# Normalised autocorrelation aggregation gated by a LoRA feed-forward, with residual add

A Trainium2 kernel in Tile, and a series of changes to it. Each change is traced through the code, then its result is given.

The 4096 rows are taken in eight macros of 512, each made of four 128-row tiles. For a macro, `corr_steps` normalises the rows on VectorE and GpSimd, writes each twice to a DRAM scratch tile, folds and transposes them, and forms power spectra and correlations by TensorE matmuls against cosine and sine tables. VectorE then picks the top lags, and ScalarE and VectorE turn their values into softmax weights. `ffn_steps` runs the LoRA feed-forward into the `zf` tiles, gathers six rolled copies of each row by indirect DMA, and `down` adds the gated result to `x`. `run` interleaves the feed-forward of macro `m` with the correlation of macro `m + 1`; the framework's dependency tracking and the slots of each tag order everything.

## The reference

~~~python
import numpy as np
import jax
import jax.numpy as jnp
def _softmax(x, axis=-1):
    return jax.nn.softmax(x, axis=axis)
def _gelu(x):
    return jax.nn.gelu(x, approximate=True)
def _silu(x):
    return jax.nn.silu(x)
def _sigmoid(x):
    return jax.nn.sigmoid(x)
def _layernorm(x, axis=-1, eps=1e-05):
    m = jnp.mean(x, axis=axis, keepdims=True)
    v = jnp.var(x, axis=axis, keepdims=True)
    return (x - m) / jnp.sqrt(v + eps)
def _scatter_add(tgt, idx, src, axis=0):
    return tgt.at[idx].add(src)
def _segment_sum(src, seg, n):
    return jax.ops.segment_sum(src, seg, n)
kernel_name = 'mk_recurrent_d1_jaxref_r4_987214'
def setup_inputs(seed: int=0):
    np.random.seed(seed)
    _w = jnp.asarray
    def _L0_attn_setup():
        import jax, jax.numpy as jnp
        import numpy as np
        import math
        FACTOR = 1
        key = jax.random.key(seed)
        x = jax.random.normal(key, (8, 128, 1024), dtype=jnp.float32)
        return {'x': x}
    _L0_attn_in = _L0_attn_setup()
    def _L0_ffn_setup():
        import jax, jax.numpy as jnp
        import numpy as np
        LORA_SCALING = 1.0 / 2.0
        def _qlora_linear(x, wq, A, B):
            w = jnp.tile(wq, (1, 4))
            base = x @ w.T
            lora = x @ A.T @ B.T
            return base + lora * LORA_SCALING
        key = jax.random.key(seed)
        ks = jax.random.split(key, 10)
        d, h, r = (1024, 2752, 2)
        return {'x': jax.random.normal(ks[0], (16, 1, d), dtype=jnp.float32), 'w1q': jax.random.normal(ks[1], (h, d // 4), dtype=jnp.float32) * 0.02, 'a1': jax.random.normal(ks[2], (r, d), dtype=jnp.float32) * 0.02, 'b1': jax.random.normal(ks[3], (h, r), dtype=jnp.float32) * 0.02, 'w3q': jax.random.normal(ks[4], (h, d // 4), dtype=jnp.float32) * 0.02, 'a3': jax.random.normal(ks[5], (r, d), dtype=jnp.float32) * 0.02, 'b3': jax.random.normal(ks[6], (h, r), dtype=jnp.float32) * 0.02, 'w2q': jax.random.normal(ks[7], (d, h // 4), dtype=jnp.float32) * 0.02, 'a2': jax.random.normal(ks[8], (r, h), dtype=jnp.float32) * 0.02, 'b2': jax.random.normal(ks[9], (d, r), dtype=jnp.float32) * 0.02}
    _L0_ffn_in = _L0_ffn_setup()
    _d = {'L0_attn_x': _L0_attn_in['x'], 'L0_ffn_w1q': _L0_ffn_in['w1q'], 'L0_ffn_a1': _L0_ffn_in['a1'], 'L0_ffn_b1': _L0_ffn_in['b1'], 'L0_ffn_w3q': _L0_ffn_in['w3q'], 'L0_ffn_a3': _L0_ffn_in['a3'], 'L0_ffn_b3': _L0_ffn_in['b3'], 'L0_ffn_w2q': _L0_ffn_in['w2q'], 'L0_ffn_a2': _L0_ffn_in['a2'], 'L0_ffn_b2': _L0_ffn_in['b2']}
    _x0 = _d['L0_attn_x']
    _d['L0_attn_x'] = jax.random.normal(jax.random.fold_in(jax.random.key(seed), 1), (2, 2048, 1024), dtype=_x0.dtype)
    del _x0
    return _d
def reference(L0_attn_x, L0_ffn_w1q, L0_ffn_a1, L0_ffn_b1, L0_ffn_w3q, L0_ffn_a3, L0_ffn_b3, L0_ffn_w2q, L0_ffn_a2, L0_ffn_b2):
    def _L0_attn_ref(x):
        import jax, jax.numpy as jnp
        import numpy as np
        import math
        FACTOR = 1
        B, C, L = x.shape
        xh = x[:, None]
        f = jnp.fft.rfft(xh, axis=-1)
        corr = jnp.fft.irfft(f * jnp.conj(f), n=L, axis=-1)
        top_k = int(FACTOR * math.log(L))
        weights, delay = jax.lax.top_k(corr, top_k)
        tmp_corr = jax.nn.softmax(weights, axis=-1)
        init_index = jnp.arange(L)
        idx = (init_index[None, None, None, None, :] + delay[..., None]) % L
        pattern = jnp.take_along_axis(xh[:, :, :, None, :], idx, axis=-1)
        delays_agg = jnp.sum(pattern * tmp_corr[..., None], axis=-2)
        return delays_agg[:, 0]
    def _L0_ffn_ref(x, w1q, a1, b1, w3q, a3, b3, w2q, a2, b2):
        import jax, jax.numpy as jnp
        import numpy as np
        LORA_SCALING = 1.0 / 2.0
        def _qlora_linear(x, wq, A, B):
            w = jnp.tile(wq, (1, 4))
            base = x @ w.T
            lora = x @ A.T @ B.T
            return base + lora * LORA_SCALING
        gate = jax.nn.silu(_qlora_linear(x, w1q, a1, b1))
        up = _qlora_linear(x, w3q, a3, b3)
        return _qlora_linear(gate * up, w2q, a2, b2)
    x = L0_attn_x
    xn = _layernorm(x, axis=-1)
    s = _L0_attn_ref(xn)
    g = _silu(_L0_ffn_ref(xn, L0_ffn_w1q, L0_ffn_a1, L0_ffn_b1, L0_ffn_w3q, L0_ffn_a3, L0_ffn_b3, L0_ffn_w2q, L0_ffn_a2, L0_ffn_b2))
    x = x + s * g
    return x
_drawn_inputs = setup_inputs
def setup_inputs(seed=0):
    import zlib
    import numpy as np
    out = dict(_drawn_inputs(seed))
    spreads = {}
    factors = {'L0_ffn_a1': 8.0,
     'L0_ffn_b1': 8.0,
     'L0_ffn_a3': 8.0,
     'L0_ffn_b3': 8.0,
     'L0_ffn_a2': 8.0,
     'L0_ffn_b2': 8.0}
    for name, (base, spread) in spreads.items():
        noise = np.random.default_rng([zlib.crc32(name.encode()), seed]).standard_normal(out[name].shape)
        drawn = base * np.exp(spread * noise) if base else spread * noise
        out[name] = jnp.asarray(drawn.astype(out[name].dtype))
    for name, factor in factors.items():
        out[name] = (out[name] * factor).astype(out[name].dtype)
    return out
~~~

## The kernel

This version passes the check below.

~~~python
from contextlib import ExitStack
import concourse.bass as bass
import concourse.tile as tile
from concourse import mybir
from concourse._compat import with_exitstack
from concourse.masks import make_identity
F32 = mybir.dt.float32
U32 = mybir.dt.uint32
I32 = mybir.dt.int32
AF = mybir.ActivationFunctionType
ALU = mybir.AluOpType
L = 1024
H = 2752
Q1 = L // 4
Q2 = H // 4
TOP = 6
EPS = 1e-5
P = 128
RT = 4
NR = RT * P
NC = 6
HS = [P] * 5 + [Q2 - 5 * P]
@with_exitstack
def block_kernel(ctx: ExitStack, tc: tile.TileContext, x, w1t, w3t, w2t, a13, b13, a2t, tf, ti, out):
    nc = tc.nc
    rows = x.shape[0]
    macros = rows // NR
    def pool(name, bufs, space=None):
        kw = {} if space is None else {"space": space}
        return ctx.enter_context(tc.tile_pool(name=name, bufs=bufs, **kw))
    const = pool("const", 1)
    p1 = pool("p1", 1)
    p2 = pool("p2", 2)
    p3 = pool("p3", 3)
    zp = pool("zp", 5)
    small = pool("small", 4)
    keep = pool("keep", 9)
    dram = pool("dram", 9, bass.MemoryType.DRAM)
    ps = pool("ps", 7, bass.MemoryType.PSUM)
    psu = pool("psu", 1, bass.MemoryType.PSUM)
    def bank(name):
        return ps.tile([P, 512], F32, tag="ps", name=name)
    ident = const.tile([P, P], F32)
    make_identity(nc, ident)
    base = const.tile([P, 1], I32)
    nc.gpsimd.iota(base, pattern=[[0, 1]], base=0, channel_multiplier=2 * L)
    basef = const.tile([P, 1], F32)
    nc.vector.tensor_copy(basef, base)
    mhalf = const.tile([P, 1], F32)
    nc.gpsimd.memset(mhalf, -0.5)
    tf_sb = const.tile([P, 24, P], F32)
    ti_sb = const.tile([P, 4, 512], F32)
    w1_sb = const.tile([P, 2, H], F32)
    w3_sb = const.tile([P, 2, H], F32)
    w2_sb = const.tile([P, NC, L], F32)
    b13_sb = const.tile([P, 2 * NC, P], F32)
    a2_sb = const.tile([P, 4 * NC, 2], F32)
    a13_sb = const.tile([P, 8, P], F32)
    def load_tables():
        nc.scalar.dma_start(tf_sb, tf)
        nc.scalar.dma_start(ti_sb, ti)
    def load_weights():
        nc.scalar.dma_start(b13_sb, b13)
        nc.scalar.dma_start(a2_sb, a2t)
        for k in range(2):
            nc.scalar.dma_start(w1_sb[:, k, :], w1t[:, k, :])
            nc.scalar.dma_start(w3_sb[:, k, :], w3t[:, k, :])
        nc.scalar.dma_start(w2_sb, w2t)
    def fold_lora():
        nat = p3.tile([P, L], F32, tag="x", name="a_nat")
        nc.sync.dma_start(nat, a13)
        ab = p1.tile([P, L], F32, tag="corr", name="a_ab")
        nc.vector.tensor_tensor(ab[:, :512], nat[:, :512], nat[:, 512:], ALU.add)
        nc.vector.tensor_tensor(ab[:, 512:], nat[:, :512], nat[:, 512:], ALU.subtract)
        yc = p1.tile([P, 512], F32, tag="yc", name="a_yc")
        nc.vector.tensor_tensor(yc[:, :256], ab[:, :256], ab[:, 256:512], ALU.add)
        nc.vector.tensor_tensor(yc[:, 256:], ab[:, :256], ab[:, 256:512], ALU.subtract)
        for half, (src, scale) in enumerate(((yc, 0.125), (ab[:, 512:], 0.25))):
            t = bank(f"a_t{half}")
            for k in range(4):
                nc.tensor.transpose(t[:, k * P : (k + 1) * P], src[:, k * P : (k + 1) * P], ident)
            nc.scalar.activation(
                a13_sb[:, 4 * half : 4 * half + 4, :].rearrange("p k m -> p (k m)"), t, AF.Copy, scale=scale
            )
    def corr_steps(m, st):
        st["scratch"], st["lag"], st["w"] = [], [], []
        box = {}
        def alloc():
            st["yT"] = p2.tile([P, 2, NR], F32, tag="yT", name=f"yT_{m}")
            box["cT"] = p1.tile([P, 2, NR], F32, tag="cT", name=f"cT_{m}")
            box["bT"] = p1.tile([P, 4, NR], F32, tag="bT", name=f"bT_{m}")
            box["pw"] = p1.tile([P, 4, NR], F32, tag="pw", name=f"pw_{m}")
        def norm(r):
            n = f"{m}_{r}"
            row = (m * RT + r) * P
            xt = p3.tile([P, L], F32, tag="x", name=f"x_{n}")
            nc.sync.dma_start(xt, x[row : row + P, :])
            stats = small.tile([P, 2, 6], F32, tag="stats", name=f"stats_{n}")
            for h in range(2):
                nc.vector.bn_stats(stats[:, h, :], xt[:, h * 512 : (h + 1) * 512])
            mv = small.tile([P, 2], F32, tag="mv", name=f"mv_{n}")
            nc.vector.bn_aggr(mv, stats)
            var = small.tile([P, 1], F32, tag="var", name=f"var_{n}")
            nc.vector.tensor_scalar(var, mv[:, 1:2], EPS, None, ALU.add)
            rstd = small.tile([P, 1], F32, tag="rstd", name=f"rstd_{n}")
            nc.gpsimd.tensor_tensor(rstd, var, mhalf, ALU.pow)
            nc.vector.tensor_scalar(xt, xt, mv[:, 0:1], rstd, ALU.subtract, ALU.mult)
            scr = dram.tile([P, 2 * L], F32, tag="scr", name=f"scr_{n}")
            nc.sync.dma_start(scr[:, :L], xt)
            nc.sync.dma_start(scr[:, L:], xt)
            st["scratch"].append(scr)
            a = p1.tile([P, 512], F32, tag="a", name=f"a_{n}")
            b = p2.tile([P, 512], F32, tag="b", name=f"b_{n}")
            yc = p1.tile([P, 512], F32, tag="yc", name=f"yc_{n}")
            nc.vector.tensor_tensor(a, xt[:, :512], xt[:, 512:], ALU.add)
            nc.gpsimd.tensor_tensor(b, xt[:, :512], xt[:, 512:], ALU.subtract)
            nc.vector.tensor_tensor(yc[:, :256], a[:, :256], a[:, 256:], ALU.add)
            nc.vector.tensor_tensor(yc[:, 256:], a[:, :256], a[:, 256:], ALU.subtract)
            box[r] = (yc, b)
        def turn(r):
            yc, b = box.pop(r)
            cols = slice(r * P, (r + 1) * P)
            t = bank(f"t1_{m}_{r}")
            for k in range(4):
                nc.tensor.transpose(t[:, k * P : (k + 1) * P], yc[:, k * P : (k + 1) * P], ident)
            t3 = t.rearrange("p (k n) -> p k n", k=4)
            nc.scalar.copy(st["yT"][:, :, cols], t3[:, 0:2, :])
            nc.scalar.copy(box["cT"][:, :, cols], t3[:, 2:4, :])
            t = bank(f"t2_{m}_{r}")
            for k in range(4):
                nc.tensor.transpose(t[:, k * P : (k + 1) * P], b[:, k * P : (k + 1) * P], ident)
            nc.scalar.copy(box["bT"][:, :, cols], t.rearrange("p (k n) -> p k n", k=4))
        def power(g):
            src = (st["yT"], box["cT"], box["bT"], box["bT"])[g]
            at, nk = ((0, 2), (4, 2), (8, 4), (16, 4))[g]
            out_g = box["pw"][:, g, :]
            for part in range(2):
                acc = bank(f"f_{m}_{g}_{part}")
                for k in range(nk):
                    nc.tensor.matmul(
                        acc, lhsT=tf_sb[:, at + part * nk + k, :], rhs=src[:, k, :], start=(k == 0), stop=(k == nk - 1)
                    )
                if part == 0:
                    nc.scalar.activation(out_g, acc, AF.Square)
                else:
                    sq = p1.tile([P, NR], F32, tag="sq", name=f"sq_{m}_{g}")
                    nc.scalar.activation(sq, acc, AF.Square)
                    nc.gpsimd.tensor_tensor(out_g, out_g, sq, ALU.add)
        def lora_in():
            acc = bank(f"u_{m}")
            src = [st["yT"][:, k, :] for k in range(2)] + [box["cT"][:, k, :] for k in range(2)]
            src += [box["bT"][:, k, :] for k in range(4)]
            for k in range(8):
                nc.tensor.matmul(acc, lhsT=a13_sb[:, k, :], rhs=src[k], start=(k == 0), stop=(k == 7))
            u = p2.tile([P, NR], F32, tag="u", name=f"u_{m}")
            nc.scalar.copy(u, acc)
            st["u"] = u
        def lags(r):
            n = f"{m}_{r}"
            cols = slice(r * P, (r + 1) * P)
            even, odd = bank(f"e_{n}"), bank(f"o_{n}")
            for acc, g0 in ((odd, 2), (even, 0)):
                for g in (g0, g0 + 1):
                    nc.tensor.matmul(
                        acc, lhsT=box["pw"][:, g, cols], rhs=ti_sb[:, g, :], start=(g == g0), stop=(g == g0 + 1)
                    )
            corr = p1.tile([P, L], F32, tag="corr", name=f"corr_{n}")
            nc.scalar.copy(corr[:, 512:], odd)
            nc.vector.tensor_tensor(corr[:, :512], even, corr[:, 512:], ALU.add)
            nc.vector.tensor_tensor(corr[:, 512:], even, corr[:, 512:], ALU.subtract)
            top = small.tile([P, 8], F32, tag="top", name=f"top_{n}")
            nc.vector.max(top, corr)
            where = small.tile([P, 8], U32, tag="where", name=f"where_{n}")
            nc.vector.max_index(where, top, corr)
            lag = keep.tile([P, 8], U32, tag="lag", name=f"lag_{n}")
            nc.vector.tensor_scalar(lag, where, float(L - 1), basef, ALU.min, ALU.add)
            low = small.tile([P, 1], F32, tag="low", name=f"low_{n}")
            nc.vector.tensor_scalar(low, top[:, 0:1], -1.0, None, ALU.mult)
            e = small.tile([P, TOP], F32, tag="e", name=f"e6_{n}")
            total = small.tile([P, 1], F32, tag="total", name=f"total_{n}")
            nc.scalar.activation(e, top[:, :TOP], AF.Exp, bias=low, accum_out=total)
            inv = small.tile([P, 1], F32, tag="inv", name=f"inv_{n}")
            nc.vector.reciprocal(inv, total)
            w = keep.tile([P, TOP], F32, tag="w", name=f"w_{n}")
            nc.vector.tensor_scalar(w, e, inv, None, ALU.mult)
            st["lag"].append(lag)
            st["w"].append(w)
        steps = [lambda: (alloc(), norm(0))]
        for r in range(1, RT):
            steps.append(lambda r=r: (turn(r - 1), norm(r)))
        steps.append(lambda: turn(RT - 1))
        steps += [lambda g=g: power(g) for g in range(4)]
        steps.append(lora_in)
        steps += [lambda r=r: lags(r) for r in range(RT)]
        return steps
    def ffn_steps(m, st):
        zf = [p1.tile([P, NR], F32, tag=f"zf{c}", name=f"zf_{m}_{c}") for c in range(NC)]
        nc.gpsimd.memset(zf[5][32:64, :], 0.0)
        u2 = psu.tile([P, NR], F32, tag="u2", name=f"u2_{m}")
        sums = {}
        late = []
        def up(c, pair):
            hs = HS[c]
            q = 2 * c + pair
            accs = []
            for jj in range(2):
                j = 2 * pair + jj
                h0 = j * Q2 + c * P
                for wi, w in enumerate((w1_sb, w3_sb)):
                    acc = bank(f"gu_{m}_{c}_{j}_{wi}")
                    for k in range(2):
                        nc.tensor.matmul(
                            acc[:hs, :], lhsT=w[:, k, h0 : h0 + hs], rhs=st["yT"][:, k, :], start=(k == 0), stop=False
                        )
                    accs.append(acc)
            for i, acc in enumerate(accs):
                at = slice(32 * i, 32 * i + 2)
                nc.tensor.matmul(acc[:hs, :], lhsT=b13_sb[at, q, :hs], rhs=st["u"][at, :], start=False, stop=True)
            while late:
                late.pop(0)()
            for jj in range(2):
                j = 2 * pair + jj
                z = zp.tile([P, NR], F32, tag="z", name=f"z_{m}_{c}_{j}")
                nc.scalar.activation(z[:hs, :], accs[2 * jj][:hs, :], AF.Silu)
                nc.vector.tensor_tensor(z[:hs, :], z[:hs, :], accs[2 * jj + 1][:hs, :], ALU.mult)
                sums.setdefault(c, []).append(z)
            if pair == 1:
                zs = sums.pop(c)
                def a2(c=c, zs=zs, hs=hs):
                    for j, z in enumerate(zs):
                        nc.tensor.matmul(
                            u2[32 * j : 32 * j + 2, :], lhsT=a2_sb[:hs, 4 * c + j, :], rhs=z[:hs, :],
                            start=(c == 0), stop=(c == NC - 1),
                        )
                late.append(a2)
                nc.gpsimd.tensor_tensor(zf[c][:hs, :], zs[0][:hs, :], zs[1][:hs, :], ALU.add)
                nc.gpsimd.tensor_tensor(zf[c][:hs, :], zf[c][:hs, :], zs[2][:hs, :], ALU.add)
                nc.vector.tensor_tensor(zf[c][:hs, :], zf[c][:hs, :], zs[3][:hs, :], ALU.add)
        def lora_mid():
            while late:
                late.pop(0)()
            low = zf[5][64:66, :]
            nc.scalar.activation(low, u2[0:2, :], AF.Copy, scale=0.5)
            for j in range(1, 4):
                nc.vector.scalar_tensor_tensor(low, u2[32 * j : 32 * j + 2, :], 0.5, low, ALU.mult, ALU.add)
        def gather(r):
            s = p2.tile([P, L], F32, tag="s", name=f"s_{m}_{r}")
            flat = st["scratch"][r].rearrange("p (n o) -> (p n) o", o=1)
            lag, w = st["lag"][r], st["w"][r]
            for k in range(TOP):
                g = p3.tile([P, L], F32, tag="roll", name=f"roll_{m}_{r}_{k}")
                nc.gpsimd.indirect_dma_start(
                    out=g, out_offset=None, in_=flat, in_offset=bass.IndirectOffsetOnAxis(ap=lag[:, k : k + 1], axis=0)
                )
                if k == 0:
                    nc.vector.tensor_scalar(s, g, w[:, 0:1], None, ALU.mult)
                else:
                    nc.vector.scalar_tensor_tensor(s, g, w[:, k : k + 1], s, ALU.mult, ALU.add)
            sums["s", r] = s
        def down(r):
            row = (m * RT + r) * P
            s = sums.pop(("s", r))
            for d in range(2):
                acc = bank(f"y_{m}_{r}_{d}")
                cols = slice(d * 512, (d + 1) * 512)
                xt = p2.tile([P, 512], F32, tag="x2", name=f"x2_{m}_{r}_{d}")
                nc.sync.dma_start(xt, x[row : row + P, cols])
                for c in range(NC):
                    k = P if c < NC - 1 else 66
                    nc.tensor.matmul(
                        acc, lhsT=zf[c][:k, r * P : (r + 1) * P], rhs=w2_sb[:k, c, cols],
                        start=(c == 0), stop=(c == NC - 1),
                    )
                g = p2.tile([P, 512], F32, tag="g", name=f"g_{m}_{r}_{d}")
                nc.scalar.activation(g, acc, AF.Silu)
                nc.vector.tensor_tensor(g, s[:, cols], g, ALU.mult)
                nc.gpsimd.tensor_tensor(s[:, cols], g, xt, ALU.add)
            nc.sync.dma_start(out[row : row + P, :], s)
        steps = []
        for c in range(NC):
            for pair in range(2):
                steps.append(lambda c=c, pair=pair: up(c, pair))
        both = {3: 0, 7: 1}
        for i, r in both.items():
            steps[i] = lambda f=steps[i], r=r: (f(), gather(r))
        steps.append(lora_mid)
        steps.append(lambda: down(0))
        steps.append(lambda: (gather(2), down(1)))
        steps.append(lambda: (gather(3), down(2)))
        steps.append(lambda: down(3))
        return steps
    def run(a, b):
        done = 0
        for i, step in enumerate(a):
            step()
            upto = (i + 1) * len(b) // len(a)
            for f in b[done:upto]:
                f()
            done = upto
    state = {}
    first = corr_steps(0, state)
    load_tables()
    fold_lora()
    for f in first[:4]:
        f()
    load_weights()
    for f in first[4:]:
        f()
    for m in range(macros):
        after = {}
        nxt = corr_steps(m + 1, after) if m + 1 < macros else []
        run(ffn_steps(m, state), nxt)
        state = after
def _tables():
    import numpy as np
    groups = [4 * (np.arange(128) + 1), 4 * np.arange(128) + 2, 2 * np.arange(128) + 1, 2 * np.arange(128) + 257]
    blocks, back = [], []
    for g, f in enumerate(groups):
        t = np.arange(256 if g < 2 else 512)
        angle = 2 * np.pi * (np.outer(t, f) % L) / L
        for table in (np.cos(angle), np.sin(angle)):
            blocks += np.split(table, len(t) // P)
        weight = np.where(f == L // 2, 1.0, 2.0) / L
        back.append(weight[:, None] * np.cos(2 * np.pi * (np.outer(f, np.arange(512)) % L) / L))
    return np.stack(blocks, 1).astype(np.float32), np.stack(back, 1).astype(np.float32)
def kernel(**inputs):
    import numpy as np
    import concourse.bacc as bacc
    from concourse.bass_utils import run_bass_kernel_spmd
    f32 = np.float32
    v = {k[3:] if k == "L0_attn_x" else k[7:]: np.asarray(a) for k, a in inputs.items()}
    xin = np.ascontiguousarray(inputs["L0_attn_x"])
    by_k = lambda w: np.ascontiguousarray(w.T.reshape(2, P, H).transpose(1, 0, 2))
    w2t = np.zeros((P, NC, L), f32)
    for c, hs in enumerate(HS):
        w2t[:hs, c] = v["w2q"].T[c * P : c * P + hs]
    w2t[64:66, NC - 1] = v["b2"].T
    a13 = np.zeros((P, L), f32)
    b13 = np.zeros((P, 2 * NC, P), f32)
    a2t = np.zeros((P, 4 * NC, 2), f32)
    for i in range(4):
        at = slice(32 * i, 32 * i + 2)
        a13[at] = v["a1" if i % 2 == 0 else "a3"]
        bt = v["b1" if i % 2 == 0 else "b3"].T
        for c, hs in enumerate(HS):
            for pair in range(2):
                h0 = (2 * pair + i // 2) * Q2 + c * P
                b13[at, 2 * c + pair, :hs] = bt[:, h0 : h0 + hs]
    for c, hs in enumerate(HS):
        for j in range(4):
            h0 = j * Q2 + c * P
            a2t[:hs, 4 * c + j] = v["a2"].T[h0 : h0 + hs]
    tf, ti = _tables()
    arrays = {
        "x": xin.reshape(-1, L), "w1t": by_k(v["w1q"]), "w3t": by_k(v["w3q"]), "w2t": w2t,
        "a13": a13, "b13": b13, "a2t": a2t, "tf": tf, "ti": ti,
    }
    nc = bacc.Bacc("TRN2", target_bir_lowering=False, num_devices=1)
    args = [nc.dram_tensor(f"in_{k}", a.shape, F32, kind="ExternalInput").ap() for k, a in arrays.items()]
    args.append(nc.dram_tensor("out_0", arrays["x"].shape, F32, kind="ExternalOutput").ap())
    with tile.TileContext(nc) as tc:
        block_kernel(tc, *args)
    r = run_bass_kernel_spmd(nc, [{f"in_{k}": a for k, a in arrays.items()}], core_ids=[0])
    return r.results[0]["out_0"].reshape(xin.shape)
~~~

## The check

Each version is built for the chip and then run in the instruction-level simulator with its race detector on. The run must end, and the outputs must be finite and agree with the reference within bounds. A version can fail by a data race (a PSUM bank conflict among them), a semaphore race, a deadlock, NaN or inf, wrong values, a read of memory that it has not written, or a refusal by the build. The simulator fills memory that was never written with NaN and refuses most reads of bytes that still belong to an earlier tile. Tile gives a tile its slot at its first write; tiles of one tag take their slots in the order in which the code first writes them, while other ready work may be reordered; a deadlock over slots is found when the kernel is built.

## Change 1, to the kernel above

~~~diff
--- before.py
+++ after.py
@@ -59,7 +59,6 @@
     def load_tables():
         nc.scalar.dma_start(tf_sb, tf)
         nc.scalar.dma_start(ti_sb, ti)
-    def load_weights():
         nc.scalar.dma_start(b13_sb, b13)
         nc.scalar.dma_start(a2_sb, a2t)
         for k in range(2):
@@ -164,10 +163,11 @@
                     nc.tensor.matmul(
                         acc, lhsT=box["pw"][:, g, cols], rhs=ti_sb[:, g, :], start=(g == g0), stop=(g == g0 + 1)
                     )
+            odd_sb = p1.tile([P, 512], F32, tag="odd", name=f"odd_{n}")
+            nc.scalar.copy(odd_sb, odd)
             corr = p1.tile([P, L], F32, tag="corr", name=f"corr_{n}")
-            nc.scalar.copy(corr[:, 512:], odd)
-            nc.vector.tensor_tensor(corr[:, :512], even, corr[:, 512:], ALU.add)
-            nc.vector.tensor_tensor(corr[:, 512:], even, corr[:, 512:], ALU.subtract)
+            nc.vector.tensor_tensor(corr[:, :512], even, odd_sb, ALU.add)
+            nc.vector.tensor_tensor(corr[:, 512:], even, odd_sb, ALU.subtract)
             top = small.tile([P, 8], F32, tag="top", name=f"top_{n}")
             nc.vector.max(top, corr)
             where = small.tile([P, 8], U32, tag="where", name=f"where_{n}")
@@ -299,12 +299,9 @@
             done = upto
     state = {}
     first = corr_steps(0, state)
+    fold_lora()
     load_tables()
-    fold_lora()
-    for f in first[:4]:
-        f()
-    load_weights()
-    for f in first[4:]:
+    for f in first:
         f()
     for m in range(macros):
         after = {}
~~~

The change moves the weight loads into `load_tables`, runs `fold_lora` before it, and copies `odd` into a new `p1` tile `odd_sb` instead of the upper half of `corr`. Two things are to be checked: whether the slots that `fold_lora` takes under `x`, `corr` and `yc` are released without needing later work, and whether all pools, with tag `odd` added, fit in an SBUF partition.

`a_nat` takes one of three `x` slots, `a_ab` the one `corr` slot and `a_yc` the one `yc` slot. `a_nat` is read by two vector instructions, `a_ab` by the two that fill `yc` and by four transposes, `a_yc` by four transposes. These readers all sit in `fold_lora` and need only `ident` and the first two of seven `ps` banks, so the slots come back from its own work.

In this kernel a pool takes `bufs` times the sum of its tags. Per partition `const` takes 100,128 bytes. `p1` takes 45,056: `corr` and `cT` at 4,096, `bT` and `pw` at 8,192, and ten tags of 2,048, `odd` among them. `p2` takes 32,768, `p3` 24,576 and `zp` 10,240. The five sum to 212,768.

The Trainium skill's page "SBUF — State Buffer" puts the usable space at about 208 KiB, 212,992 bytes, so 224 remain at most. `small` comes next with `stats` at 64 bytes and nine tags at 32, times four: 1,408 bytes. It cannot be placed.

Verdict: the build refuses it.

Result: the version was refused by the build.

~~~text
ValueError: Not enough space for pool "small" with 1.375 kb per partition, max_allocated=0 in MemoryType.SB. There was 0.0625 kb per partition left
  Pool allocated at kernel.py:30
  line 359, in kernel: block_kernel(tc, *args)
~~~

## Change 2, to the kernel above

~~~diff
--- before.py
+++ after.py
@@ -59,7 +59,6 @@
     def load_tables():
         nc.scalar.dma_start(tf_sb, tf)
         nc.scalar.dma_start(ti_sb, ti)
-    def load_weights():
         nc.scalar.dma_start(b13_sb, b13)
         nc.scalar.dma_start(a2_sb, a2t)
         for k in range(2):
@@ -67,9 +66,9 @@
             nc.scalar.dma_start(w3_sb[:, k, :], w3t[:, k, :])
         nc.scalar.dma_start(w2_sb, w2t)
     def fold_lora():
-        nat = p3.tile([P, L], F32, tag="x", name="a_nat")
+        nat = p2.tile([P, L], F32, tag="x", name="a_nat")
         nc.sync.dma_start(nat, a13)
-        ab = p1.tile([P, L], F32, tag="corr", name="a_ab")
+        ab = p2.tile([P, L], F32, tag="corr", name="a_ab")
         nc.vector.tensor_tensor(ab[:, :512], nat[:, :512], nat[:, 512:], ALU.add)
         nc.vector.tensor_tensor(ab[:, 512:], nat[:, :512], nat[:, 512:], ALU.subtract)
         yc = p1.tile([P, 512], F32, tag="yc", name="a_yc")
@@ -143,7 +142,7 @@
                 if part == 0:
                     nc.scalar.activation(out_g, acc, AF.Square)
                 else:
-                    sq = p1.tile([P, NR], F32, tag="sq", name=f"sq_{m}_{g}")
+                    sq = p2.tile([P, NR], F32, tag="sq", name=f"sq_{m}_{g}")
                     nc.scalar.activation(sq, acc, AF.Square)
                     nc.gpsimd.tensor_tensor(out_g, out_g, sq, ALU.add)
         def lora_in():
@@ -260,11 +259,11 @@
         def down(r):
             row = (m * RT + r) * P
             s = sums.pop(("s", r))
+            xt = p1.tile([P, L], F32, tag="x2", name=f"x2_{m}_{r}")
+            nc.sync.dma_start(xt, x[row : row + P, :])
             for d in range(2):
                 acc = bank(f"y_{m}_{r}_{d}")
                 cols = slice(d * 512, (d + 1) * 512)
-                xt = p2.tile([P, 512], F32, tag="x2", name=f"x2_{m}_{r}_{d}")
-                nc.sync.dma_start(xt, x[row : row + P, cols])
                 for c in range(NC):
                     k = P if c < NC - 1 else 66
                     nc.tensor.matmul(
@@ -274,7 +273,7 @@
                 g = p2.tile([P, 512], F32, tag="g", name=f"g_{m}_{r}_{d}")
                 nc.scalar.activation(g, acc, AF.Silu)
                 nc.vector.tensor_tensor(g, s[:, cols], g, ALU.mult)
-                nc.gpsimd.tensor_tensor(s[:, cols], g, xt, ALU.add)
+                nc.gpsimd.tensor_tensor(s[:, cols], g, xt[:, cols], ALU.add)
             nc.sync.dma_start(out[row : row + P, :], s)
         steps = []
         for c in range(NC):
@@ -300,11 +299,9 @@
     state = {}
     first = corr_steps(0, state)
     load_tables()
+    first[0]()
     fold_lora()
-    for f in first[:4]:
-        f()
-    load_weights()
-    for f in first[4:]:
+    for f in first[1:]:
         f()
     for m in range(macros):
         after = {}
~~~

The change merges the weight loads into `load_tables`, moves `nat`, `ab` and `sq` to `p2`, loads `xt` whole in `down`, and runs `fold_lora` after `first[0]`. Two things are to be checked: whether the one `yc` slot can pass from `norm(0)` to `a_yc` given the order of first writes under `ps`, and whether all tags of all pools fit in an SBUF partition.

`first[0]()` runs `norm(0)`, which fills `yc_0_0`; its last readers are the transposes of `turn(0)` into `t1_0_0`. `fold_lora` is traced between the two. `a_yc` waits for the one `yc` slot, held by `yc_0_0`. That tile is released after `t1_0_0` is written, `t1_0_0` follows `a_t0` under tag `ps`, and `a_t0` is transposed from `a_yc`. The circle closes with `ps` banks free. This is a real fault, but slots are handed out when the context exits, after `block_kernel` has claimed pool space.

For the space, `const` takes 100,128 bytes per partition. `p1` holds `corr`, `cT` and `x2` at 4,096, `bT` and `pw` at 8,192 and eight tags of 2,048: 45,056. `p2` holds `yT`, `s`, `x`, `corr` at 4,096 and `b`, `u`, `g`, `sq` at 2,048, twice: 49,152. That is 194,336.

`p3` keeps `x` and `roll`, three slots each: 24,576. The Trainium skill's "SBUF — State Buffer" page gives about 212,992 usable bytes, leaving 18,656 at most, so `p3` does not fit.

Verdict: the build refuses it.

Result: the version was refused by the build.

~~~text
ValueError: Not enough space for pool "p3" with 24 kb per partition, max_allocated=0 in MemoryType.SB. There was 18.0625 kb per partition left
  Pool allocated at kernel.py:30
  line 359, in kernel: block_kernel(tc, *args)
~~~

## Change 3, to the kernel above

~~~diff
--- before.py
+++ after.py
@@ -59,7 +59,6 @@
     def load_tables():
         nc.scalar.dma_start(tf_sb, tf)
         nc.scalar.dma_start(ti_sb, ti)
-    def load_weights():
         nc.scalar.dma_start(b13_sb, b13)
         nc.scalar.dma_start(a2_sb, a2t)
         for k in range(2):
@@ -299,12 +298,9 @@
             done = upto
     state = {}
     first = corr_steps(0, state)
+    fold_lora()
     load_tables()
-    fold_lora()
-    for f in first[:4]:
-        f()
-    load_weights()
-    for f in first[4:]:
+    for f in first:
         f()
     for m in range(macros):
         after = {}
~~~

The change puts the weight loads into `load_tables`, drops the separate `load_weights` call, and runs `fold_lora` before the tables are loaded. Two things are to be checked: whether the slots of `a_nat`, `a_ab` and `a_yc` are freed by `fold_lora`'s own work before `norm` and `lags` need those tags, and whether every constant tile that `load_tables` or `fold_lora` fills is written before its first reader.

`nc.sync.dma_start(nat, a13)` fills `a_nat`, and the two vector instructions that write `ab` read it. `ab` is read by the two that write `yc` and by four transposes from `ab[:, 512:]`; `yc` is read by four transposes. These need `ident`, made above, and go to `a_t0` and `a_t1`, the first two of seven `ps` banks, each emptied by an `AF.Copy` activation. No later step feeds this chain, so it finishes by itself: `norm(0)` waits for the one `yc` slot and `lags(0)` for the one `corr` slot, and both are returned. `x` has three slots.

`load_tables` issues nine loads: `tf_sb`, `ti_sb`, `b13_sb`, `a2_sb`, halves `k = 0, 1` of `w1_sb` and of `w3_sb`, and `w2_sb`. The halves cover the middle dimension of 2. `a13_sb` has eight blocks, and `fold_lora` writes four per `half`. The readers are `power`, `lags`, `lora_in`, `up`, `a2` and `down`; all are traced after these writes, so each is made to wait for the writes of what it reads.

Verdict: it passes the check.

Result: the version passed the check.

## Change 4, on top of change 3

~~~diff
--- before.py
+++ after.py
@@ -184,9 +184,12 @@
             nc.vector.tensor_scalar(w, e, inv, None, ALU.mult)
             st["lag"].append(lag)
             st["w"].append(w)
+        steps = [alloc]
+        steps += [lambda r=r: norm(r) for r in range(RT)]
+        turns = [lambda r=r: turn(r) for r in range(RT)]
         steps = [lambda: (alloc(), norm(0))]
         for r in range(1, RT):
-            steps.append(lambda r=r: (turn(r - 1), norm(r)))
+            steps.append(lambda r=r: (norm(r), turn(r - 1)))
         steps.append(lambda: turn(RT - 1))
         steps += [lambda g=g: power(g) for g in range(4)]
         steps.append(lora_in)
~~~

The change issues `norm(r)` before `turn(r - 1)` within each step and adds two lists, `steps` and `turns`, of which the first is reassigned and the second is unused. Two things are to be checked: whether `turn(r - 1)` can release the one `yc` slot without waiting on `norm(r)`, and whether the final `steps` runs `alloc` and each `norm` and `turn` once, with each `box` entry set before it is popped.

`norm(r)` writes its `yc` on VectorE and must wait for the one slot, held by the tile of `norm(r - 1)`. That tile is freed by the first four transposes of `turn(r - 1)`. They read `yc` and `ident` and write a `ps` bank, and `norm(r)` writes no `ps` tile, so the order of banks is that of the turns. The rest of `turn(r - 1)` is transposes of `b` and ScalarE copies into `yT`, `cT` and `bT`. None of its inputs comes from `norm(r)`, and `norm(r)` issues nothing on TensorE or ScalarE, so its wait holds up neither engine. `b` has two slots, enough for the tiles of `r - 1` and `r`. The slot therefore passes on.

`steps = [lambda: (alloc(), norm(0))]` replaces the first list before anything is called, and the lambdas of `turns` stay uncalled. Step 0 runs `alloc` and sets `box[0]`. Steps 1 to 3 set `box[1]` to `box[3]` and pop `box[0]` to `box[2]`; step 4 pops `box[3]`. Each `norm` and `turn` runs once, with `r=r` bound.

Verdict: it passes the check.

Result: the version passed the check.

## Change 5, on top of change 4

~~~diff
--- before.py
+++ after.py
@@ -59,6 +59,7 @@
     def load_tables():
         nc.scalar.dma_start(tf_sb, tf)
         nc.scalar.dma_start(ti_sb, ti)
+    def load_weights():
         nc.scalar.dma_start(b13_sb, b13)
         nc.scalar.dma_start(a2_sb, a2t)
         for k in range(2):
@@ -163,10 +164,11 @@
                     nc.tensor.matmul(
                         acc, lhsT=box["pw"][:, g, cols], rhs=ti_sb[:, g, :], start=(g == g0), stop=(g == g0 + 1)
                     )
+            odd_sb = p1.tile([P, 512], F32, tag="odd", name=f"odd_{n}")
+            nc.scalar.copy(odd_sb, odd)
             corr = p1.tile([P, L], F32, tag="corr", name=f"corr_{n}")
-            nc.scalar.copy(corr[:, 512:], odd)
-            nc.vector.tensor_tensor(corr[:, :512], even, corr[:, 512:], ALU.add)
-            nc.vector.tensor_tensor(corr[:, 512:], even, corr[:, 512:], ALU.subtract)
+            nc.vector.tensor_tensor(corr[:, :512], even, odd_sb, ALU.add)
+            nc.vector.tensor_tensor(corr[:, 512:], even, odd_sb, ALU.subtract)
             top = small.tile([P, 8], F32, tag="top", name=f"top_{n}")
             nc.vector.max(top, corr)
             where = small.tile([P, 8], U32, tag="where", name=f"where_{n}")
@@ -301,9 +303,10 @@
             done = upto
     state = {}
     first = corr_steps(0, state)
+    load_tables()
+    first[0]()
     fold_lora()
-    load_tables()
-    for f in first:
+    for f in first[1:]:
         f()
     for m in range(macros):
         after = {}
~~~

The change splits the weight loads out into `load_weights`, stages `odd` in a new tile `odd_sb`, and runs `load_tables`, `first[0]` and `fold_lora` in that order before the other steps. Two things are to be checked: whether `w1_sb`, `w3_sb`, `w2_sb`, `b13_sb` and `a2_sb` are written before they are read, and whether the one `yc` slot can pass from `norm(0)` to `a_yc`.

The loads of `w1_sb`, `w3_sb`, `w2_sb`, `b13_sb` and `a2_sb` now stand under `def load_weights():`, while the start-up runs `load_tables()`, `first[0]()`, `fold_lora()` and `first[1:]`. `up`, `a2` and `down` would read tiles without a write: one fault. `yc_0_0` from `norm(0)` holds the one `yc` slot until `turn(0)` writes `t1_0_0`; that tile follows `a_t0` under `ps`, `a_t0` needs `a_yc`, and `a_yc` needs the slot: a second fault, a closed circle. The circle is found in scheduling, where a tile also gets its slot, at its first write; that is done when the context exits, and `block_kernel` claims pool space before it.

`odd_sb` adds tag `odd`, 2,048 bytes per partition, to `p1`. `p1` then has `corr`, `cT` at 4,096, `bT`, `pw` at 8,192 and ten tags of 2,048: 45,056. With `const` 100,128, `p2` 32,768, `p3` 24,576 and `zp` 10,240 the sum is 212,768.

A partition's usable space is about 208 KiB, leaving 224 bytes at most. `small` needs four times 352, or 1,408 bytes, and is the pool that cannot be placed.

Verdict: the build refuses it.

Result: the version was refused by the build.

~~~text
ValueError: Not enough space for pool "small" with 1.375 kb per partition, max_allocated=0 in MemoryType.SB. There was 0.0625 kb per partition left
  Pool allocated at kernel.py:30
  line 364, in kernel: block_kernel(tc, *args)
~~~

## Change 6, on top of change 3

~~~diff
--- before.py
+++ after.py
@@ -163,10 +163,11 @@
                     nc.tensor.matmul(
                         acc, lhsT=box["pw"][:, g, cols], rhs=ti_sb[:, g, :], start=(g == g0), stop=(g == g0 + 1)
                     )
+            odd_sb = p1.tile([P, 512], F32, tag="odd", name=f"odd_{n}")
+            nc.scalar.copy(odd_sb, odd)
             corr = p1.tile([P, L], F32, tag="corr", name=f"corr_{n}")
-            nc.scalar.copy(corr[:, 512:], odd)
-            nc.vector.tensor_tensor(corr[:, :512], even, corr[:, 512:], ALU.add)
-            nc.vector.tensor_tensor(corr[:, 512:], even, corr[:, 512:], ALU.subtract)
+            nc.vector.tensor_tensor(corr[:, :512], even, odd_sb, ALU.add)
+            nc.vector.tensor_tensor(corr[:, 512:], even, odd_sb, ALU.subtract)
             top = small.tile([P, 8], F32, tag="top", name=f"top_{n}")
             nc.vector.max(top, corr)
             where = small.tile([P, 8], U32, tag="where", name=f"where_{n}")
@@ -298,9 +299,10 @@
             done = upto
     state = {}
     first = corr_steps(0, state)
+    load_tables()
+    first[0]()
     fold_lora()
-    load_tables()
-    for f in first:
+    for f in first[1:]:
         f()
     for m in range(macros):
         after = {}
~~~

The change copies `odd` into a new `p1` tile `odd_sb` and runs `load_tables` and `first[0]` before `fold_lora`. Two things are to be checked: whether all pools, with tag `odd` added, fit in an SBUF partition, and whether `a_yc` can obtain the one `yc` slot from `norm(0)` when `turn(0)` and `fold_lora` both write `ps` tiles in code order.

`odd_sb = p1.tile([P, 512], F32, tag="odd", name=f"odd_{n}")` adds a tag of 2,048 bytes per partition. `p1` now holds `corr` and `cT` at 4,096, `bT` and `pw` at 8,192, and ten tags of 2,048: 45,056 bytes. `const` takes 100,128, `p2` two times 16,384, `p3` three times 8,192 and `zp` five times 2,048. These pools, all opened before `small`, sum to 212,768. The usable space is about 208 KiB, so 224 bytes are left at most. `small` asks for four slots of `stats` at 64 bytes and of nine tags at 32, in all 1,408. It does not fit, and the build stops there.

`norm(0)` in `first[0]()` gives `yc_0_0` the one `yc` slot, and the transposes of `turn(0)` into `t1_0_0` release it. `fold_lora` comes in between: `a_t0` must be first written before `t1_0_0`, it is transposed from `a_yc`, and `a_yc` waits for the slot of `yc_0_0`. The circle is a second fault. Slots are assigned at the exit of the context, so the space in `block_kernel` is met first.

Verdict: the build refuses it.

Result: the version was refused by the build.

~~~text
ValueError: Not enough space for pool "small" with 1.375 kb per partition, max_allocated=0 in MemoryType.SB. There was 0.0625 kb per partition left
  Pool allocated at kernel.py:30
  line 360, in kernel: block_kernel(tc, *args)
~~~
